# A change to a kernel

A Trainium2 kernel in raw Bass. Each change is traced through the code before it is run; then its result is given, and at the end why.

## The inputs

From the reference program:

~~~python
kernel_name = 'mk_cond_seq_d2_seqx_r2_87fb6e'
~~~

The reference program's inputs, by name, type and shape:

~~~text
x: float32 [8, 512, 512]
cond_2048: float32 [8, 1024]
mask_BxSx1_fk1: float32 [8, 512, 1]
mask_BxS_ik0: int32 [8, 512]
L0_cond_ln_w: float32 [512]
L0_cond_ln_b: float32 [512]
L0_cond_Wq: float32 [512, 512]
L0_cond_bq: float32 [512]
L0_cond_Wk: float32 [512, 512]
L0_cond_bk: float32 [512]
L0_cond_Wv: float32 [512, 512]
L0_cond_bv: float32 [512]
L0_cond_W_emb: float32 [1024, 1024]
L0_cond_b_emb: float32 [1024]
L0_cond_ln2_w: float32 [512]
L0_cond_ln2_b: float32 [512]
L0_cond_W_out: float32 [512, 512]
L0_cond_b_out: float32 [512]
L1_cond_norm_scale: float32 [512]
L1_cond_norm_bias: float32 [512]
L1_cond_Wq: float32 [512, 512]
L1_cond_bq: float32 [512]
L1_cond_Wk: float32 [512, 512]
L1_cond_bk: float32 [512]
L1_cond_Wv: float32 [512, 512]
L1_cond_bv: float32 [512]
L1_cond_film_emb_W: float32 [1024, 1024]
L1_cond_film_emb_b: float32 [1024]
L1_cond_film_norm_scale: float32 [512]
L1_cond_film_norm_bias: float32 [512]
L1_cond_film_out_W: float32 [512, 512]
L1_cond_film_out_b: float32 [512]
~~~

## The kernel

This version passes the check below. Parts that the changes do not touch are left out, as marked.

~~~python
from contextlib import ExitStack
import concourse.bass as bass
from concourse import mybir
P = 128
LAYERS = 2
B, S, D, E = 8, 512, 512, 1024
T = S // P
C = D // P
KE = E // P
UNITS = LAYERS * B
HEADS = (8, 16)
# ... lines 12 to 23 stand in the diff
ALU = mybir.AluOpType
ACT = mybir.ActivationFunctionType
AX_X = mybir.AxisListType.X
# ... lines 27 to 32 stand in the diff
assert len(SLOTS) % RING == 0
def order(u):
# ... lines 35 to 54 left out
        before, n = order(now)[place]
        if slot(before, n) == slot(name, i):
            return before.rstrip("'"), n, now + OFFSET[before.rstrip("'")] - (before == "O'")
def build(nc, x_d, emb_d, mask0_d, mask1_d, maskcol0_d, maskcol1_d, w_d, bias_d, wemb_d, cols_d, ident_d, blocks_d, out_d):
    with ExitStack() as ctx:
        def sb(name, shape, dt):
            return ctx.enter_context(nc.sbuf_tensor("sb_" + name, shape, dt))
        def sem(name):
            return ctx.enter_context(nc.semaphore(name))
        x = sb("x", [P, B * T, D], F32)
        w_hi = [sb(f"w_hi{i}", [P, C, D], F16) for i in range(5)]
        w_lo = [sb(f"w_lo{i}", [P, C, D], F16) for i in range(5)]
        w_stage = sb("w_stage", [P, C, D], F32)
        xh_or_h = sb("xh_or_h", [P, T, D], F32)
# ... lines 69 to 72 left out
        xt_hi = sb("xt_hi", [P, C, S], F16)
        xt_lo = sb("xt_lo", [P, C, S], F16)
        ht_hi = sb("ht_hi", [P, C, S], F16)
        ht_lo = sb("ht_lo", [P, C, S], F16)
        att = sb("att", [P, C, P], F32)
        tanh = sb("tanh", [P, 2, S], F32)
        mask_raw = sb("mask_raw", [P, S], F32)
        mask_add = sb("mask_add", [P, S], F32)
# ... lines 81 to 90 stand in the diff
        film_now = sb("film_now", [P, 4, C], F32)
        mask_cols = sb("mask_cols", [P, LAYERS, B, T], F32)
        mask_int = sb("mask_int", [P, B, T], I32)
        mask_now = sb("mask_now", [P, T], F32)
        emb = sb("emb", [P, KE, B], F32)
        emb_half = sb("emb_half", [P, KE, B], F32)
        emb_tanh = sb("emb_tanh", [P, KE, B], F32)
        film_f = sb("film_f", [P, 2 * C, B], F32)
        film_g = sb("film_g", [P, C, B], F32)
        film_s = sb("film_s", [P, C, B], F32)
        peak = sb("peak", [P, LAYERS, 8], F32)
        peak_all = sb("peak_all", [P, LAYERS, 8], F32)
        scale_up = sb("scale_up", [P, LAYERS, 8], F32)
# ... lines 104 to 112 stand in the diff
        k_shift = sb("k_shift", [P, C], F32)
        k_sum = sb("k_sum", [P, C], F32)
# ... lines 115 to 118 left out
        minus_half = sb("minus_half", [P, T], F32)
        x_stats = sb("x_stats", [P, T, 6], F32)
# ... lines 121 to 127 stand in the diff
        y_var = sb("y_var", [P, T], F32)
        y_rstd = sb("y_rstd", [P, T], F32)
        y_add = sb("y_add", [P, T], F32)
# ... lines 131 to 137 stand in the diff
            return x[:, bass.ds(b * T, T), :] if not isinstance(b, int) else x[:, b * T:b * T + T, :]
        def xt(b, t):
            return x[:, bass.ds(b * T + t, 1), :].squeeze(1) if not isinstance(b, int) else x[:, b * T + t, :]
        def batch(unit, layer):
            return unit - layer * B
        last_ht_hi, last_ht_lo = xt_hi, xt_lo
# ... lines 144 to 165 stand in the diff
        q_max_ready, q_centred, q_exp, q_summed, q_recip_ready = (
            sem("q_max_ready"), sem("q_centred"), sem("q_exp"), sem("q_summed"), sem("q_recip_ready"))
        x_stats_ready, x_mv_ready, x_var_ready, x_rstd_ready, x_affine_ready = (
# ... lines 169 to 179 stand in the diff
        @block.sync
        def _(sp):
            def load_mask(layer, b):
                src = (mask0_d, mask1_d)[layer]
                row = src[b:b + 1, :] if isinstance(b, int) else src[bass.ds(b, 1), :]
                dst = mask_raw[:] if layer == 0 else mask_raw[:].bitcast(I32)
                sp.dma_start(dst, row.broadcast_to([P, S])).then_inc(mask_loaded, 16)
# ... lines 187 to 208 stand in the diff
                    sp.wait_ge(mask_ready, u + 1)
                    load_mask(following, batch(u + 1, following))
                if back == 1:
                    sp.wait_ge(x_new, 4 * u)
                    store(batch(u - 1, 1))
# ... lines 214 to 216 left out
            def load_x(b, loaded):
                sp.dma_start(xu(b), x_d[b].rearrange("(t p) d -> p t d", p=P)).then_inc(loaded, 16)
# ... lines 219 to 224 left out
            sp.dma_start(mask_int[:], maskcol1_d).then_inc(cols_loaded, 16)
            sp.dma_start(emb[:], emb_d).then_inc(cols_loaded, 16)
            load_w(0, V_)
            load_mask(0, 0)
            load_w(0, Q_)
# ... lines 230 to 248 stand in the diff
            for t in range(T):
                sp.wait_ge(x_new, 4 * (UNITS - 1) + t + 1)
                sp.dma_start(out_d[B - 1, t * P:t * P + P, :], xt(B - 1, t)).then_inc(out_stored, 16)
            sp.wait_ge(out_stored, 16 * (B - 1 + T))
        @block.tensor
        def _(pe):
            def take_bank(name, i, u):
                before = previous_user(name, i, u)
                if before is not None:
                    stage, n, unit = before
                    pe.wait_ge(FREES[stage], 4 * unit + n + 1)
                return bank(name, i)
            def product(out, pairs):
                for n, (lhs, rhs) in enumerate(pairs):
                    last = nc.tensor.matmul(out, lhs, rhs, start=(n == 0), stop=(n == len(pairs) - 1))
# ... lines 264 to 283 stand in the diff
                    last = nc.tensor.transpose(out[:, j * P:j * P + P], source(i, j), ident[:])
                last.then_inc(done[name], 1)
            def turn_x(u):
                for i in range(C):
# ... lines 288 to 317 stand in the diff
                    pe.wait_ge(q_exp, 4 * u + i + 1)
                    turn("QT", i, u, lambda t, c: q[:, t, c * P:c * P + P])
                pe.wait_ge(att_ready, u + 1)
                for t in range(T):
                    pe.wait_ge(qt_ready, 4 * u + t + 1)
                    out = take_bank("Y", t, u)
                    for c in range(C):
# ... lines 325 to 347 stand in the diff
                    pe.wait_ge(k_normed, 4 * (batch(u, 1) + 1))
                for i in range(T):
# ... lines 350 to 358 stand in the diff
                    pe.wait_ge(att_ready, u)
                for c in range(C):
                    f = slice(c * P, c * P + P)
                    left, right = (kt_or_y, v) if front == 0 else (v, kt_or_y)
                    last = product(att_ps[:, c, :], [(left[:, t, f], right[:, t, f]) for t in range(T)])
                last.then_inc(att_summed, 1)
                if following is not None:
# ... lines 366 to 376 stand in the diff
                banks = [take_bank("YT", i, u) for i in range(C)]
                for t in range(T):
                    pe.wait_ge(yh_ready, 4 * (u - 1) + t + 1)
# ... lines 380 to 386 left out
                for c in range(C):
                    pe.wait_ge(ht_lo_ready, 4 * (u - 1) + c + 1)
                    for i in range(T):
# ... lines 390 to 392 left out
                        last = nc.tensor.matmul(banks[i], last_ht_lo[:, c, s], hi[:, c, :], start=False, stop=(c == C - 1))
# ... lines 394 to 410 stand in the diff
            step(UNITS - 1, 1, 1, None)
            last_step(UNITS, 1)
        @block.vector
        def _(dve):
            links = [0]
            def link(ins):
                links[0] += 1
                ins.then_inc(dve_chain, 1)
                dve.wait_ge(dve_chain, links[0])
# ... lines 420 to 422 left out
            def power(layer, n):
# ... lines 424 to 466 stand in the diff
                link(nc.vector.tensor_scalar(film_f[:, 0:C, :], film_f[:, 0:C, :], 1.0, None, ALU.add))
                link(nc.vector.tensor_tensor(film_g[:], film_f[:, 0:C, :], wide(LN2_W), ALU.mult))
                link(nc.vector.tensor_tensor(film_s[:], film_f[:, 0:C, :], wide(LN2_B), ALU.mult))
                link(nc.vector.tensor_tensor(film_s[:], film_s[:], film_f[:, C:2 * C, :], ALU.add))
                link(nc.vector.tensor_reduce(peak[:, layer, 4:5], film_g[:].rearrange("p c b -> p (c b)"), AX_X, ALU.max,
                                             apply_absolute_value=True))
# ... lines 473 to 489 left out
            def x_statistics(unit, layer):
# ... lines 491 to 495 left out
                wait_here(x_stats_ready, 4 * (unit + 1), 4)
                for t in range(T):
                    nc.vector.bn_aggr(x_mean_var[:, t, :], x_stats[:, t, :]).then_inc(x_mv_ready, 1)
                dve.wait_ge(x_mv_ready, 4 * (unit + 1))
# ... lines 500 to 512 stand in the diff
                    dve.wait_ge(x_biased, unit + 1)
                    b = batch(unit, back)
                    for t in tiles:
                        dve.wait_ge(done["O"], 4 * unit + t + 1)
                        nc.vector.scalar_tensor_tensor(out=xt(b, t), in0=bank("O", t), scalar=down_o[:, back:back + 1],
                                                       in1=xt(b, t), op0=ALU.mult, op1=ALU.add).then_inc(x_new, 1)
                if back is not None:
                    dve.wait_ge(y_rstd_ready, u)
                    nc.vector.scalar_tensor_tensor(out=y_add[:], in0=y_mean_var[:, :, 0], scalar=-1.0, in1=y_rstd[:],
                                                   op0=ALU.mult, op1=ALU.mult).then_inc(y_affine_ready, 1)
# ... lines 523 to 528 stand in the diff
                    if front == 0:
                        nc.vector.tensor_scalar(mask_add[:], mask_raw[:], 1.0, mask_scale[:], ALU.subtract, ALU.mult
# ... lines 531 to 538 left out
                    for i in range(C):
                        wait_here(done["K"], 4 * u + i + 1, i)
# ... lines 541 to 560 stand in the diff
                    dve.wait_ge(k_exp, 4 * (u + 1))
# ... lines 562 to 567 left out
                if back is not None:
                    for c in range(C):
                        dve.wait_ge(film_read, 4 * (u - 1) + c + 1)
                        nc.vector.scalar_tensor_tensor(out=xh_or_h[:, c, :], in0=tanh[:, c % 2, :], scalar=1.0,
# ... lines 572 to 596 stand in the diff
                    by_head = lambda a: a.rearrange("p (h e) -> p h e", h=heads)
                    wide = lambda a: a.unsqueeze(2).broadcast_to([P, heads, D // heads])
                    for t in range(T):
                        dve.wait_ge(done["Q"], 4 * u + t + 1)
                        nc.vector.scalar_tensor_tensor(out=q[:, t, :], in0=bank("Q", t), scalar=scale_down[:, front, Q_:Q_ + 1],
                                                       in1=bias_q[front][:], op0=ALU.mult, op1=ALU.add).then_inc(q_biased, 1)
                        dve.wait_ge(q_biased, 4 * u + t + 1)
                        nc.vector.tensor_reduce(q_max[:, t, 0:heads], by_head(q[:, t, :]), AX_X, ALU.max).then_inc(q_max_ready, 1)
# ... lines 605 to 612 stand in the diff
                    if front == 0:
                        for c in range(C):
                            last = nc.vector.scalar_tensor_tensor(out=att[:, c, :], in0=att_ps[:, c, :],
                                                                  scalar=k_recip[:, c:c + 1], in1=blocks[:, 0, :],
                                                                  op0=ALU.mult, op1=ALU.mult)
                    else:
# ... lines 619 to 628 stand in the diff
                    dve.wait_ge(q_summed, 4 * (u + 1))
# ... lines 630 to 636 left out
                if front is not None:
# ... lines 638 to 649 left out
                    dve.wait_ge(y_mv_ready, 4 * (u + 1))
# ... lines 651 to 689 stand in the diff
            with dve.Fori(B + 1, UNITS - 1) as u:
                step(u, 1, 1, 1)
# ... lines 692 to 694 left out
        def _(act):
            def split_high(layer, m):
                act.wait_ge(w_scale_ready, 4 * layer + m + 1)
                if layer == 1 and m != K_:
# ... lines 699 to 717 stand in the diff
                    nc.scalar.copy((ht_hi if front is not None else last_ht_hi)[:, c, :], xh_or_h[:, c, :]).then_inc(ht_hi_ready, 1)
                if back is not None:
# ... lines 720 to 730 left out
                if back is not None:
                    act.wait_ge(film_now_ready, u)
                    for c in range(C):
# ... lines 734 to 736 left out
                        nc.scalar.activation(tanh[:, c % 2, :], bank("YT", c), ACT.Tanh, bias=film_now[:, 1, c:c + 1],
                                             scale=film_now[:, 0, c:c + 1])
                        nc.scalar.activation(xh_or_h[:, c, :], bank("YT", c), ACT.Identity, bias=film_now[:, 3, c:c + 1],
                                             scale=film_now[:, 2, c:c + 1]).then_inc(film_read, 1)
                        if c and front is None:
# ... lines 742 to 749 stand in the diff
                        act.wait_ge(done["KT"], 4 * u + t + 1)
                        nc.scalar.activation(kt_or_y[:, t, :], bank("KT", t), ACT.Copy, scale=mask_now[:, t:t + 1]
                                             ).then_inc(kt_ready, 1)
                if following is not None:
                    normalise_x(u + 1, following, u if back is not None else None)
                if front is not None:
                    for t in range(T):
# ... lines 757 to 767 stand in the diff
                        nc.scalar.copy(k_or_qt[:, t, :], bank("QT", t)).then_inc(qt_ready, 1)
                if prep == 1:
                    split_high(1, Q_)
# ... lines 771 to 784 stand in the diff
                step(u, 1, 1, 1)
# ... lines 786 to 788 left out
        def _(pool):
# ... lines 790 to 795 stand in the diff
                nc.gpsimd.tensor_tensor(xu(b), xu(b), bias_o[layer][:].unsqueeze(1).broadcast_to([P, T, D]), ALU.add
                                        ).then_inc(x_biased, 1)
# ... lines 798 to 803 stand in the diff
            def step(u, front, back, following, prep=None):
# ... lines 805 to 812 stand in the diff
                    hi, lo = (ht_hi, ht_lo) if front is not None else (last_ht_hi, last_ht_lo)
                    for c in range(C):
# ... lines 815 to 836 stand in the diff
            pool.wait_ge(row_bias_loaded[1], 48)
# ... lines 838 to 882 left out
~~~

## The check

Each version is built for the chip and then run in the instruction-level simulator with its race detector on. The run must end, and the outputs must be finite and agree with the reference within bounds. A version can fail by a data race, a semaphore race, a deadlock, NaN or inf, wrong values, a read of memory that it has not written, or a refusal by the build. The simulator fills memory that was never written with NaN and refuses most reads of bytes that still belong to an earlier tile. The race detector takes semaphore waits and drains, with what follows from them, as order. Queue order serves between TensorE's matmuls and transposes, except in the row-tile case below; on another engine it does not order a compute instruction's write after an earlier compute instruction's read, whatever the distance. It also counts as data races, when nothing orders them, two engines on one PSUM bank and 32-partition quadrant, reads included; two matmuls from different row tiles of one tiling mode into one bank and quadrant; and two Pool instructions in which different Q7 cores both read or both write the same 16 partitions, the cores being counted from each operand's start partition. A wait on an engine's compute instruction covers its earlier compute instructions. Most reads of SBUF or PSUM bytes last written under another tensor's name are refused, padding included.

## Change 1, to the kernel above

~~~diff
--- before.py
+++ after.py
@@ -12,12 +12,11 @@
 EPS = 1e-5
 RING = 6
 UP = 2.0**13
-X_SCALE = 2.0**11
 NORM_MAX = float(D) ** 0.5 * 1.001
 MASK_ADD = 1e6
 MASKED_OUT = -3e38
 EXP_BITS = 0x7F800000
-TINY = 2.0**-60
+TINY = 2.0**-38
 F32 = mybir.dt.float32
 F16 = mybir.dt.float16
 I32 = mybir.dt.int32
@@ -27,6 +26,7 @@
 RMAX = bass.bass_isa.ReduceOp.max
 LN_W, LN_B, B_K, LN2_W, LN2_B, B_EMB = 0, 4, 8, 12, 16, 20
 COLS = 28
+LN = 7
 STAGES = [("K", 0), ("YT", -1), ("V", 0), ("KT", 0), ("Q", 0), ("XT", 1), ("O", -1), ("QT", 0), ("Y", 0)]
 OFFSET = dict(STAGES)
 SLOTS = [(name, i) for name, _ in STAGES for i in range(4)]
@@ -81,10 +81,9 @@
         bias_q = [sb(f"bias_q{i}", [P, D], F32) for i in range(LAYERS)]
         bias_v = [sb(f"bias_v{i}", [P, D], F32) for i in range(LAYERS)]
         bias_o = [sb(f"bias_o{i}", [P, D], F32) for i in range(LAYERS)]
-        bias_k = sb("bias_k", [P, LAYERS, C], F32)
         wemb = sb("wemb", [P, 2, KE, P], F32)
         cols = sb("cols", [P, LAYERS, COLS], F32)
-        lnb_wide = sb("lnb_wide", [P, C, P], F32)
+        ln_now = sb("ln_now", [P, LAYERS, 2, C], F32)
         ident = sb("ident", [P, P], F32)
         blocks = sb("blocks", [P, LAYERS, P], F32)
         film = [sb(f"film{i}", [P, B, 4, C], F32) for i in range(LAYERS)]
@@ -104,9 +103,6 @@
         scale_down = sb("scale_down", [P, LAYERS, 8], F32)
         down_o = sb("down_o", [P, LAYERS], F32)
         mask_scale = sb("mask_scale", [P, 1], F32)
-        row_peak = sb("row_peak", [P, C], F32)
-        w_scale = sb("w_scale", [P, C], F32)
-        ones = sb("ones", [P, C], F32)
         warm = sb("warm", [P, 1], F32)
         k_max = sb("k_max", [P, C], F32)
         k_top = sb("k_top", [P, C], F32)
@@ -121,7 +117,6 @@
         x_mean_var = sb("x_mean_var", [P, T, 2], F32)
         x_var = sb("x_var", [P, T], F32)
         x_rstd = sb("x_rstd", [P, T], F32)
-        x_mul = sb("x_mul", [P, T], F32)
         x_add = sb("x_add", [P, T], F32)
         y_stats = sb("y_stats", [P, T, 6], F32)
         y_mean_var = sb("y_mean_var", [P, T, 2], F32)
@@ -131,7 +126,7 @@
         spare = sb("spare", [P, 6], F32)
         ring = [ctx.enter_context(nc.psum_tensor(f"ring{i}", [P, 512], F32)) for i in range(RING)]
         att_ps = ctx.enter_context(nc.psum_tensor("att_ps", [P, C, P], F32))
-        prep_ps = ctx.enter_context(nc.psum_tensor("prep_ps", [P, 512], F32))
+        film_ps = ctx.enter_context(nc.psum_tensor("film_ps", [P, 2 * C * B], F32))
         def bank(name, i):
             return ring[slot(name, i)][:]
         def xu(b):
@@ -144,22 +139,24 @@
         K_, V_, Q_, O_ = range(4)
         HELD = ((0, 1, 2, 3), (4, 0, 1, 2))
         stages = ((w_stage, kt_or_y, v, w_stage), (w_stage,) * 4)
+        wemb0 = x[:, 4 * T:8 * T, :].rearrange("p (k h) d -> p k (h d)", k=KE)
         x0_loaded, x1_loaded, x_loaded = sem("x0_loaded"), sem("x1_loaded"), sem("x_loaded")
         cols_loaded = sem("cols_loaded")
         row_bias_loaded = [sem(f"row_bias_loaded{i}") for i in range(LAYERS)]
         w_loaded = [sem(f"w_loaded{i}") for i in range(4)]
+        wemb0_loaded = sem("wemb0_loaded")
         wemb_loaded = [sem(f"wemb_loaded{i}") for i in range(2)]
         mask_loaded = sem("mask_loaded")
         out_stored = sem("out_stored")
         done = {name: sem("pe_" + name) for name, _ in STAGES}
         att_summed = sem("att_summed")
-        bias_summed, film_summed = sem("bias_summed"), sem("film_summed")
+        film_summed = sem("film_summed")
         k_masked, film_read, v_ready, kt_ready = sem("k_masked"), sem("film_read"), sem("v_ready"), sem("kt_ready")
-        q_biased, xt_lo_ready, x_new, qt_ready = sem("q_biased"), sem("xt_lo_ready"), sem("x_new"), sem("qt_ready")
+        q_biased, xn_ready, x_new, qt_ready = sem("q_biased"), sem("xn_ready"), sem("x_new"), sem("qt_ready")
         y_ready = sem("y_ready")
-        FREES = {"K": k_masked, "YT": film_read, "V": v_ready, "KT": kt_ready, "Q": q_biased, "XT": xt_lo_ready,
+        FREES = {"K": k_masked, "YT": film_read, "V": v_ready, "KT": kt_ready, "Q": q_biased, "XT": xn_ready,
                  "O": x_new, "QT": qt_ready, "Y": y_ready}
-        att_ready, bias_read, film_ps_read = sem("att_ready"), sem("bias_read"), sem("film_ps_read")
+        att_ready, film_ps_read = sem("att_ready"), sem("film_ps_read")
         mask_ready, mask_now_ready, film_now_ready = sem("mask_ready"), sem("mask_now_ready"), sem("film_now_ready")
         k_normed = sem("k_normed")
         k_top_ready, k_shift_ready, k_exp, k_recip_ready = sem("k_top_ready"), sem("k_shift_ready"), sem("k_exp"), sem("k_recip_ready")
@@ -169,11 +166,13 @@
             sem("x_stats_ready"), sem("x_mv_ready"), sem("x_var_ready"), sem("x_rstd_ready"), sem("x_affine_ready"))
         y_stats_ready, y_mv_ready, y_var_ready, y_rstd_ready, y_affine_ready = (
             sem("y_stats_ready"), sem("y_mv_ready"), sem("y_var_ready"), sem("y_rstd_ready"), sem("y_affine_ready"))
-        xh_ready, yh_ready, xt_hi_ready = sem("xh_ready"), sem("yh_ready"), sem("xt_hi_ready")
+        xh_ready, yh_ready = sem("xh_ready"), sem("yh_ready")
+        xt_hi_ready, xt_lo_ready = sem("xt_hi_ready"), sem("xt_lo_ready")
         h_ready, ht_hi_ready, ht_lo_ready, x_biased = sem("h_ready"), sem("ht_hi_ready"), sem("ht_lo_ready"), sem("x_biased")
         w_peak, w_peak_all, w_scale_ready, w_hi_ready, w_ready = (
             sem("w_peak"), sem("w_peak_all"), sem("w_scale_ready"), sem("w_hi_ready"), sem("w_ready"))
         film_peak, film_peak_all = sem("film_peak"), sem("film_peak_all")
+        ln_peak, ln_peak_all, ln_ready = sem("ln_peak"), sem("ln_peak_all"), sem("ln_ready")
         consts_ready, emb_tanh_ready, emb_ready = sem("consts_ready"), sem("emb_tanh_ready"), sem("emb_ready")
         dve_chain = sem("dve_chain")
         block = ctx.enter_context(nc.Block())
@@ -187,22 +186,18 @@
             def load_w(layer, m):
                 if (layer, m) == (0, O_):
                     sp.wait_ge(w_ready, 1)
-                    sp.wait_ge(bias_summed, 1)
-                elif (layer, m) == (1, K_):
-                    sp.wait_ge(w_ready, 4)
                 elif layer:
                     sp.wait_ge(w_ready, 4 * layer + m)
-                    sp.wait_ge(bias_summed, 3 * layer + m)
                 sp.dma_start(stages[layer][m][:], w_d[layer][m].rearrange("(c p) n -> p c n", p=P)).then_inc(w_loaded[m], 16)
             def load_row_biases(layer):
                 for dst, src in zip((bias_v, bias_q, bias_o), bias_d[layer]):
                     sp.dma_start(dst[layer][:], src.rearrange("(a d) -> a d", a=1).broadcast_to([P, D])).then_inc(
                         row_bias_loaded[layer], 16)
-            def load_wemb(layer):
-                for j in range(2 * C):
-                    if layer or j >= 2:
-                        sp.wait_ge(film_summed, 2 * C * layer + j - 1)
-                    sp.dma_start(wemb[:, j % 2], wemb_d[layer].rearrange("(k p) n -> p k n", p=P)[:, :, j * P:j * P + P]
+            def load_wemb1(js):
+                for j in js:
+                    if j >= 2:
+                        sp.wait_ge(film_summed, 2 * C + j - 1)
+                    sp.dma_start(wemb[:, j % 2], wemb_d[1].rearrange("(k p) n -> p k n", p=P)[:, :, j * P:j * P + P]
                                  ).then_inc(wemb_loaded[j % 2], 16)
             def step(u, back, following):
                 if following is not None:
@@ -230,19 +225,23 @@
             load_row_biases(0)
             load_x(1, x1_loaded)
             load_w(0, O_)
-            for b in range(2, B):
+            sp.dma_start(wemb0, wemb_d[0].rearrange("(k p) n -> p k n", p=P)).then_inc(wemb0_loaded, 16)
+            load_row_biases(1)
+            for b in range(2, 4):
                 load_x(b, x_loaded)
-            load_row_biases(1)
+            load_wemb1(range(2))
+            step(0, None, 0)
+            sp.wait_ge(film_summed, 2 * C)
+            for b in range(4, B):
+                load_x(b, x_loaded)
             load_w(1, K_)
-            step(0, None, 0)
-            load_wemb(0)
             with sp.Fori(1, B - 1) as u:
                 step(u, 0, 0)
             step(B - 1, 0, 1)
             for m in (V_, Q_, O_):
                 load_w(1, m)
             step(B, 0, 1)
-            load_wemb(1)
+            load_wemb1(range(2, 2 * C))
             with sp.Fori(B + 1, UNITS - 1) as u:
                 step(u, 1, 1)
             step(UNITS - 1, 1, None)
@@ -264,20 +263,24 @@
                 return last
             def split_pairs(lhs_hi, lhs_lo, rhs_hi, rhs_lo):
                 return [p for c in range(C) for p in ((lhs_hi(c), rhs_hi(c)), (lhs_hi(c), rhs_lo(c)), (lhs_lo(c), rhs_hi(c)))]
-            def project_features(name, u, m, layer):
+            def nothing(i):
+                pass
+            def project_features(name, u, m, layer, between=nothing):
                 hi, lo = w_hi[HELD[layer][m]], w_lo[HELD[layer][m]]
                 for i in range(C):
                     f = slice(i * P, i * P + P)
                     out = take_bank(name, i, u)
                     product(out, split_pairs(lambda c: hi[:, c, f], lambda c: lo[:, c, f],
                                              lambda c: xt_hi[:, c, :], lambda c: xt_lo[:, c, :])).then_inc(done[name], 1)
-            def project_tokens(name, u, m, layer, a_hi, a_lo, tiles=range(T)):
+                    between(i)
+            def project_tokens(name, u, m, layer, a_hi, a_lo, tiles=range(T), between=nothing):
                 hi, lo = w_hi[HELD[layer][m]], w_lo[HELD[layer][m]]
                 for i in tiles:
                     s = slice(i * P, i * P + P)
                     out = take_bank(name, i, u)
                     product(out, split_pairs(lambda c: a_hi[:, c, s], lambda c: a_lo[:, c, s],
                                              lambda c: hi[:, c, :], lambda c: lo[:, c, :])).then_inc(done[name.rstrip("'")], 1)
+                    between(i)
             def turn(name, i, u, source):
                 out = take_bank(name, i, u)
                 for j in range(4):
@@ -288,30 +291,20 @@
                     if i == 0:
                         pe.wait_ge(xh_ready, 4 * (u + 2))
                     turn("XT", i, u, lambda c, t: xh_or_h[:, t, c * P:c * P + P])
-            def sum_bias(layer, m):
-                pe.wait_ge(w_loaded[m], 16 * (layer + 1))
-                n = 3 * layer + m
-                if m == V_:
-                    pe.wait_ge(consts_ready, 2 + layer)
-                if n:
-                    pe.wait_ge(bias_read, n)
-                if layer and m == K_:
-                    pe.wait_ge(film_ps_read, layer)
-                w = stages[layer][m]
-                if m == K_:
-                    for i in range(C):
-                        last = product(prep_ps[:, i:i + 1], [
-                            (w[:, c, i * P:i * P + P], cols[:, layer, LN_B + c:LN_B + c + 1]) for c in range(C)])
-                else:
-                    last = product(prep_ps[:], [(lnb_wide[:, c, :], w[:, c, :]) for c in range(C)])
-                last.then_inc(bias_summed, 1)
-            def sum_film(layer):
-                if layer == 0:
-                    pe.wait_ge(emb_ready, 1)
-                pe.wait_ge(bias_read, 3 * (layer + 1))
-                for j in range(2 * C):
-                    pe.wait_ge(wemb_loaded[j % 2], 16 * (C * layer + j // 2 + 1))
-                    product(prep_ps[:, j * B:j * B + B], [(wemb[:, j % 2, k, :], emb[:, k, :]) for k in range(KE)]
+            def sum_film(layer, js):
+                if js[0] == 0:
+                    if layer == 0:
+                        pe.wait_ge(emb_ready, 1)
+                        pe.wait_ge(wemb0_loaded, 16)
+                    else:
+                        pe.wait_ge(film_ps_read, 1)
+                for j in js:
+                    if layer == 0:
+                        w = wemb0[:, :, j * P:j * P + P]
+                    else:
+                        pe.wait_ge(wemb_loaded[j % 2], 16 * (j // 2 + 1))
+                        w = wemb[:, j % 2]
+                    product(film_ps[:, j * B:j * B + B], [(w[:, k, :], emb[:, k, :]) for k in range(KE)]
                             ).then_inc(film_summed, 1)
             def attend(u):
                 for i in range(T):
@@ -325,23 +318,23 @@
                         last = nc.tensor.matmul(out[:, c * P:c * P + P], k_or_qt[:, t, c * P:c * P + P], att[:, c, :],
                                                 start=True, stop=True)
                     last.then_inc(done["Y"], 1)
-            def step(u, front, back, following, prep=None):
-                first = prep == "first" or (isinstance(u, int) and u == 0)
+            def step(u, front, back, following, first=False):
+                def film_after(n):
+                    def between(i):
+                        if i % 2:
+                            sum_film(front, [n + i // 2])
+                    return between if first and front else nothing
                 pe.wait_ge(xt_lo_ready, 4 * (u + 1))
                 if first:
                     pe.wait_ge(w_ready, 4 * front + K_ + 1)
-                project_features("K", u, K_, front)
-                if prep == 1:
-                    sum_bias(1, K_)
-                if isinstance(u, int) and u == 0:
-                    sum_bias(0, Q_)
+                project_features("K", u, K_, front, film_after(0))
                 if back is not None:
                     pe.wait_ge(yh_ready, 4 * u)
                     for i in range(C):
                         turn("YT", i, u, lambda c, t: kt_or_y[:, t, c * P:c * P + P])
                 if first:
                     pe.wait_ge(w_ready, 4 * front + V_ + 1)
-                project_tokens("V", u, V_, front, xt_hi, xt_lo)
+                project_tokens("V", u, V_, front, xt_hi, xt_lo, between=film_after(2))
                 if front == 0:
                     pe.wait_ge(k_exp, 4 * (u + 1))
                 else:
@@ -350,9 +343,7 @@
                     turn("KT", i, u, lambda t, c: k_or_qt[:, c, t * P:t * P + P])
                 if first:
                     pe.wait_ge(w_ready, 4 * front + Q_ + 1)
-                project_tokens("Q", u, Q_, front, xt_hi, xt_lo)
-                if prep == 1:
-                    sum_bias(1, V_)
+                project_tokens("Q", u, Q_, front, xt_hi, xt_lo, between=film_after(4))
                 pe.wait_ge(kt_ready, 4 * (u + 1))
                 pe.wait_ge(v_ready, 4 * (u + 1))
                 if not isinstance(u, int) or u:
@@ -366,11 +357,12 @@
                     turn_x(u)
                 else:
                     attend(u)
+                if first and front == 0:
+                    sum_film(0, range(2 * C))
                 if back is not None:
                     pe.wait_ge(ht_lo_ready, 4 * u)
-                    project_tokens("O", u, O_, back, ht_hi, ht_lo, range(T if following is not None else T - 1))
-                if prep == 1:
-                    sum_bias(1, Q_)
+                    project_tokens("O", u, O_, back, ht_hi, ht_lo, range(T if following is not None else T - 1),
+                                   film_after(6))
                 if following is not None:
                     attend(u)
             def last_step(u, layer):
@@ -394,17 +386,13 @@
                         if c == C - 1:
                             last.then_inc(done["O"], 1)
             pe.wait_ge(cols_loaded, 96)
-            sum_bias(0, K_)
             turn_x(-1)
-            sum_bias(0, V_)
-            step(0, 0, None, 0)
-            sum_film(0)
+            step(0, 0, None, 0, first=True)
             pe.wait_ge(w_ready, O_ + 1)
             with pe.Fori(1, B - 1) as u:
                 step(u, 0, 0, 0)
-            step(B - 1, 0, 0, 1, prep=1)
-            step(B, 1, 0, 1, prep="first")
-            sum_film(1)
+            step(B - 1, 0, 0, 1)
+            step(B, 1, 0, 1, first=True)
             pe.wait_ge(w_ready, 4 + O_ + 1)
             with pe.Fori(B + 1, UNITS - 1) as u:
                 step(u, 1, 1, 1)
@@ -424,43 +412,51 @@
                 at = (slice(None), layer, slice(n, n + 1))
                 link(nc.vector.tensor_scalar(scale_down[at].bitcast(I32), peak_all[at].bitcast(I32), EXP_BITS, None, ALU.bitwise_and))
                 link(nc.vector.tensor_scalar(scale_up[at].bitcast(I32), scale_down[at].bitcast(I32), EXP_BITS, None, ALU.bitwise_xor))
-            def read_bias(layer, m):
-                dve.wait_ge(bias_summed, 3 * layer + m + 1)
-                if m == K_:
-                    ins = nc.vector.tensor_tensor(bias_k[:, layer, :], prep_ps[:, 0:C], cols[:, layer, B_K:B_K + C], ALU.add)
-                else:
-                    dve.wait_ge(row_bias_loaded[layer], 48)
-                    row = (None, bias_v, bias_q)[m][layer]
-                    ins = nc.vector.tensor_tensor(row[:], prep_ps[:], row[:], ALU.add)
-                ins.then_inc(bias_read, 1)
             def find_peak(layer, m):
                 dve.wait_ge(w_loaded[m], 16 * (layer + 1))
-                link(nc.vector.tensor_reduce(row_peak[:], stages[layer][m][:], AX_X, ALU.max, apply_absolute_value=True))
-                if m != O_:
-                    link(nc.vector.tensor_tensor(row_peak[:], row_peak[:], cols[:, layer, LN_W:LN_W + C], ALU.mult))
-                link(nc.vector.tensor_reduce(peak[:, layer, m:m + 1], row_peak[:], AX_X, ALU.max, apply_absolute_value=True))
-                nc.vector.tensor_scalar(peak[:, layer, m:m + 1], peak[:, layer, m:m + 1], TINY, None, ALU.max).then_inc(w_peak, 1)
+                at = peak[:, layer, m:m + 1]
+                link(nc.vector.tensor_reduce(at, stages[layer][m][:].rearrange("p c n -> p (c n)"), AX_X, ALU.max,
+                                             apply_absolute_value=True))
+                nc.vector.tensor_scalar(at, at, TINY, None, ALU.max).then_inc(w_peak, 1)
             def find_scale(layer, m):
                 dve.wait_ge(w_peak_all, 4 * layer + m + 1)
                 power(layer, m)
-                up = scale_up[:, layer, m:m + 1]
-                weights = ones[:] if m == O_ else cols[:, layer, LN_W:LN_W + C]
-                nc.vector.tensor_scalar(w_scale[:], weights, up, UP, ALU.mult, ALU.mult).then_inc(w_scale_ready, 1)
-                down = scale_down[:, layer, m:m + 1]
-                link(nc.vector.tensor_scalar(down, down, 0.5 / UP if m == O_ else 0.5 / UP / X_SCALE, None, ALU.mult))
+                up, down = scale_up[:, layer, m:m + 1], scale_down[:, layer, m:m + 1]
+                nc.vector.tensor_scalar(up, up, UP, None, ALU.mult).then_inc(w_scale_ready, 1)
+                if m == O_:
+                    link(nc.vector.tensor_scalar(down, down, 0.5 / UP, None, ALU.mult))
+                else:
+                    link(nc.vector.tensor_scalar(down, down, 0.5 / UP, scale_down[:, layer, LN:LN + 1], ALU.mult, ALU.mult))
                 if layer == 0 and m == K_:
-                    link(nc.vector.tensor_scalar(mask_scale[:], up, UP * X_SCALE, MASK_ADD, ALU.mult, ALU.mult))
+                    dve.wait_ge(w_scale_ready, 1)
+                    link(nc.vector.tensor_scalar(mask_scale[:], up, scale_up[:, layer, LN:LN + 1], MASK_ADD, ALU.mult, ALU.mult))
             def split_low(layer, m):
                 for c in range(C):
                     dve.wait_ge(w_hi_ready, 4 * (4 * layer + m) + c + 1)
                     last = nc.vector.scalar_tensor_tensor(out=w_lo[HELD[layer][m]][:, c, :], in0=stages[layer][m][:, c, :],
-                                                          scalar=w_scale[:, c:c + 1], in1=w_hi[HELD[layer][m]][:, c, :],
+                                                          scalar=scale_up[:, layer, m:m + 1], in1=w_hi[HELD[layer][m]][:, c, :],
                                                           op0=ALU.mult, op1=ALU.subtract)
                 last.then_inc(w_ready, 1)
+            def ln_peaks(layer):
+                for n, at in ((4, LN_W), (5, LN_B)):
+                    link(nc.vector.tensor_reduce(peak[:, layer, n:n + 1], cols[:, layer, at:at + C], AX_X, ALU.max,
+                                                 apply_absolute_value=True))
+                at = peak[:, layer, LN:LN + 1]
+                link(nc.vector.scalar_tensor_tensor(out=at, in0=peak[:, layer, 4:5], scalar=NORM_MAX,
+                                                    in1=peak[:, layer, 5:6], op0=ALU.mult, op1=ALU.add))
+                nc.vector.tensor_scalar(at, at, TINY, None, ALU.max).then_inc(ln_peak, 1)
+            def ln_scales(layer):
+                dve.wait_ge(ln_peak_all, layer + 1)
+                power(layer, LN)
+                up, down = scale_up[:, layer, LN:LN + 1], scale_down[:, layer, LN:LN + 1]
+                link(nc.vector.tensor_scalar(up, up, UP, None, ALU.mult))
+                link(nc.vector.tensor_scalar(down, down, 0.5 / UP, None, ALU.mult))
+                nc.vector.tensor_scalar(ln_now[:, layer, 0, :], cols[:, layer, LN_W:LN_W + C], up, None, ALU.mult).then_inc(ln_ready, 1)
+                nc.vector.tensor_scalar(ln_now[:, layer, 1, :], cols[:, layer, LN_B:LN_B + C], up, None, ALU.mult).then_inc(ln_ready, 1)
             def prepare_film(layer):
                 wide = lambda at: cols[:, layer, at:at + C].unsqueeze(2).broadcast_to([P, C, B])
                 dve.wait_ge(film_summed, 2 * C * (layer + 1))
-                ins = nc.vector.tensor_tensor(film_f[:], prep_ps[:, 0:2 * C * B].rearrange("p (j b) -> p j b", b=B),
+                ins = nc.vector.tensor_tensor(film_f[:], film_ps[:, 0:2 * C * B].rearrange("p (j b) -> p j b", b=B),
                                               cols[:, layer, B_EMB:B_EMB + 2 * C].unsqueeze(2).broadcast_to([P, 2 * C, B]), ALU.add)
                 ins.then_inc(film_ps_read, 1)
                 dve.wait_ge(film_ps_read, layer + 1)
@@ -500,13 +496,8 @@
                 nc.vector.tensor_scalar(x_var[:], x_mean_var[:, :, 1], EPS, None, ALU.add).then_inc(x_var_ready, 1)
             def x_affine(unit):
                 dve.wait_ge(x_rstd_ready, unit + 1)
-                nc.vector.tensor_scalar(x_mul[:], x_rstd[:], X_SCALE, None, ALU.mult).then_inc(x_affine_ready, 1)
-                nc.vector.scalar_tensor_tensor(out=x_add[:], in0=x_mean_var[:, :, 0], scalar=-X_SCALE, in1=x_rstd[:],
+                nc.vector.scalar_tensor_tensor(out=x_add[:], in0=x_mean_var[:, :, 0], scalar=-1.0, in1=x_rstd[:],
                                                op0=ALU.mult, op1=ALU.mult).then_inc(x_affine_ready, 1)
-            def x_low_part(unit):
-                for c in range(C):
-                    dve.wait_ge(xt_hi_ready, 4 * unit + c + 1)
-                    nc.vector.tensor_tensor(xt_lo[:, c, :], bank("XT", c), xt_hi[:, c, :], ALU.subtract).then_inc(xt_lo_ready, 1)
             def step(u, front, back, following, prep=None):
                 u_is_first = isinstance(u, int) and u == 0
                 def residual(tiles, unit):
@@ -523,6 +514,8 @@
                     b = batch(u - 1, back)
                     src = film[back][:, b] if isinstance(b, int) else film[back][:, bass.ds(b, 1)].squeeze(1)
                     nc.vector.tensor_copy(film_now[:], src).then_inc(film_now_ready, 1)
+                if front is None:
+                    residual(range(T - 1), u - 2)
                 if front is not None:
                     heads = HEADS[front]
                     dve.wait_ge(mask_loaded, 16 * (u + 1))
@@ -541,20 +534,20 @@
                         nc.vector.tensor_tensor_reduce(k_or_qt[:, i, :], bank("K", i), mask_add[:],
                                                        scale_down[:, front, K_:K_ + 1], -3.4e38, ALU.add, ALU.max,
                                                        k_max[:, i:i + 1]).then_inc(k_masked, 1)
+                    bias_k = cols[:, front, B_K:B_K + C]
                     dve.wait_ge(k_masked, 4 * (u + 1))
-                    nc.vector.tensor_tensor(k_top[:], k_max[:], bias_k[:, front, :], ALU.add).then_inc(k_top_ready, 1)
+                    nc.vector.tensor_tensor(k_top[:], k_max[:], bias_k, ALU.add).then_inc(k_top_ready, 1)
                     dve.wait_ge(k_top_ready, u + 1)
-                    nc.vector.tensor_tensor(k_shift[:], bias_k[:, front, :], k_top[:], ALU.subtract).then_inc(k_shift_ready, 1)
-                if prep:
-                    find_peak(1, K_ if prep == 1 else O_)
+                    nc.vector.tensor_tensor(k_shift[:], bias_k, k_top[:], ALU.subtract).then_inc(k_shift_ready, 1)
+                if prep == 1:
+                    find_peak(1, K_)
                 if u_is_first:
                     split_low(0, V_)
-                    read_bias(0, V_)
                     find_peak(0, Q_)
                 if following is not None:
                     x_statistics(u + 1, following)
-                if prep:
-                    find_scale(1, K_ if prep == 1 else O_)
+                if prep == 1:
+                    find_scale(1, K_)
                 if u_is_first:
                     find_scale(0, Q_)
                 if front is not None:
@@ -572,25 +565,24 @@
                                                        in1=xh_or_h[:, c, :], op0=ALU.add, op1=ALU.mult).then_inc(h_ready, 1)
                         if front is None and c == 1:
                             residual((T - 1,), u - 2)
-                if prep:
-                    split_low(1, K_ if prep == 1 else O_)
-                if prep == 1:
-                    read_bias(1, K_)
+                    if front is None:
+                        residual(range(T), u - 1)
+                if prep == 1:
+                    split_low(1, K_)
                 if u_is_first:
                     split_low(0, Q_)
-                    read_bias(0, Q_)
                     find_peak(0, O_)
                 if front is not None:
                     for t in range(T):
                         dve.wait_ge(done["V"], 4 * u + t + 1)
                         nc.vector.scalar_tensor_tensor(out=v[:, t, :], in0=bank("V", t), scalar=scale_down[:, front, V_:V_ + 1],
                                                        in1=bias_v[front][:], op0=ALU.mult, op1=ALU.add).then_inc(v_ready, 1)
-                if prep == 1:
-                    find_peak(1, V_)
+                if prep:
+                    find_peak(1, V_ if prep == 1 else O_)
                 if following is not None:
                     x_affine(u + 1)
-                if prep == 1:
-                    find_scale(1, V_)
+                if prep:
+                    find_scale(1, V_ if prep == 1 else O_)
                 if u_is_first:
                     find_scale(0, O_)
                 if front is not None:
@@ -605,8 +597,8 @@
                         dve.wait_ge(q_max_ready, 4 * u + t + 1)
                         nc.vector.tensor_tensor(by_head(q[:, t, :]), by_head(q[:, t, :]), wide(q_max[:, t, 0:heads]),
                                                 ALU.subtract).then_inc(q_centred, 1)
-                    if prep == 1:
-                        split_low(1, V_)
+                    if prep:
+                        split_low(1, V_ if prep == 1 else O_)
                     if u_is_first:
                         split_low(0, O_)
                     dve.wait_ge(att_summed, u + 1)
@@ -619,10 +611,6 @@
                         last = nc.vector.tensor_tensor(att[:], att_ps[:], blocks[:, 1:2, :].broadcast_to([P, C, P]), ALU.mult)
                     last.then_inc(att_ready, 1)
                 if following is not None:
-                    x_low_part(u + 1)
-                if prep == 1:
-                    read_bias(1, V_)
-                if front is not None:
                     for t in range(T):
                         dve.wait_ge(q_exp, 4 * u + t + 1)
                         nc.vector.tensor_reduce(q_sum[:, t, 0:heads], by_head(q[:, t, :]), AX_X, ALU.add).then_inc(q_summed, 1)
@@ -651,39 +639,33 @@
                     nc.vector.tensor_scalar(y_var[:], y_mean_var[:, :, 1], EPS, None, ALU.add).then_inc(y_var_ready, 1)
                 if prep == 1:
                     split_low(1, Q_)
-                    read_bias(1, Q_)
-                if back is not None and following is None:
-                    residual(range(T if front is None else T - 1), u - 1)
-            def widen_ln_b(layer):
-                nc.vector.tensor_copy(lnb_wide[:], cols[:, layer, LN_B:LN_B + C].unsqueeze(2).broadcast_to([P, C, P])
-                                      ).then_inc(consts_ready, 1)
             nc.vector.memset(minus_half[:], -0.5).then_inc(consts_ready, 1)
-            nc.vector.memset(ones[:], 1.0)
             dve.wait_ge(x0_loaded, 16)
             x_statistics(0, 0)
             dve.wait_ge(cols_loaded, 96)
-            widen_ln_b(0)
+            ln_peaks(0)
             x_affine(0)
+            ln_scales(0)
             find_peak(0, K_)
             link(nc.vector.tensor_scalar(mask_cols[:, 1], mask_int[:], 1.0, None, ALU.not_equal))
             link(nc.vector.tensor_scalar(emb_half[:], emb[:], 0.5, None, ALU.mult))
             find_scale(0, K_)
-            x_low_part(0)
             split_low(0, K_)
             find_peak(0, V_)
             find_scale(0, V_)
-            read_bias(0, K_)
             dve.wait_ge(emb_tanh_ready, 1)
             nc.vector.scalar_tensor_tensor(out=emb[:], in0=emb_tanh[:], scalar=1.0, in1=emb_half[:], op0=ALU.add, op1=ALU.mult
                                            ).then_inc(emb_ready, 1)
+            dve.wait_ge(row_bias_loaded[0], 48)
             dve.wait_ge(x1_loaded, 16)
             step(0, 0, None, 0)
+            ln_peaks(1)
             prepare_film(0)
+            ln_scales(1)
+            dve.wait_ge(row_bias_loaded[1], 48)
             dve.wait_ge(x_loaded, 16 * (B - 2))
             with dve.Fori(1, B - 1) as u:
                 step(u, 0, 0, 0)
-            dve.wait_ge(bias_summed, 3)
-            widen_ln_b(1)
             step(B - 1, 0, 0, 1, prep=1)
             step(B, 1, 0, 1, prep=2)
             prepare_film(1)
@@ -699,19 +681,25 @@
                     act.wait_ge(done[("K", "V", "Q")[HELD[1][m]]], 4 * B)
                 for c in range(C):
                     nc.scalar.activation(w_hi[HELD[layer][m]][:, c, :], stages[layer][m][:, c, :], ACT.Copy,
-                                         scale=w_scale[:, c:c + 1]).then_inc(w_hi_ready, 1)
+                                         scale=scale_up[:, layer, m:m + 1]).then_inc(w_hi_ready, 1)
             def normalise_x(unit, layer, after_h):
                 b = batch(unit, layer)
-                act.wait_ge(x_affine_ready, 2 * (unit + 1))
+                act.wait_ge(x_affine_ready, unit + 1)
                 if after_h is not None:
                     act.wait_ge(ht_lo_ready, 4 * after_h)
+                elif unit:
+                    act.wait_ge(xt_lo_ready, 4 * unit)
                 for t in range(T):
                     nc.scalar.activation(xh_or_h[:, t, :], xt(b, t), ACT.Identity, bias=x_add[:, t:t + 1],
-                                         scale=x_mul[:, t:t + 1]).then_inc(xh_ready, 1)
-            def x_high_part(unit):
+                                         scale=x_rstd[:, t:t + 1]).then_inc(xh_ready, 1)
+            def turned_x(unit, layer):
+                act.wait_ge(done["XT"], 4 * (unit + 1))
                 for c in range(C):
-                    act.wait_ge(done["XT"], 4 * unit + c + 1)
-                    nc.scalar.copy(xt_hi[:, c, :], bank("XT", c)).then_inc(xt_hi_ready, 1)
+                    nc.scalar.activation(xh_or_h[:, c, :], bank("XT", c), ACT.Identity, bias=ln_now[:, layer, 1, c:c + 1],
+                                         scale=ln_now[:, layer, 0, c:c + 1]).then_inc(xn_ready, 1)
+                for c in range(C):
+                    act.wait_ge(xn_ready, 4 * unit + c + 1)
+                    nc.scalar.copy(xt_hi[:, c, :], xh_or_h[:, c, :]).then_inc(xt_hi_ready, 1)
             def step(u, front, back, following, prep=None):
                 def high(c):
                     act.wait_ge(h_ready, 4 * (u - 1) + c + 1)
@@ -742,8 +730,8 @@
                             high(c - 1)
                     for c in range(C) if front is not None else (C - 1,):
                         high(c)
-                if prep:
-                    split_high(1, K_ if prep == 1 else O_)
+                if prep == 1:
+                    split_high(1, K_)
                 if front is not None:
                     act.wait_ge(mask_now_ready, u + 1)
                     for t in range(T):
@@ -757,11 +745,11 @@
                         act.wait_ge(q_centred, 4 * u + t + 1)
                         nc.scalar.activation(q[:, t, :], q[:, t, :], ACT.Exp).then_inc(q_exp, 1)
                 if following is not None:
-                    x_high_part(u + 1)
+                    turned_x(u + 1, following)
                 if isinstance(u, int) and u == 0:
                     split_high(0, O_)
-                if prep == 1:
-                    split_high(1, V_)
+                if prep:
+                    split_high(1, V_ if prep == 1 else O_)
                 if front is not None:
                     for t in range(T):
                         act.wait_ge(done["QT"], 4 * u + t + 1)
@@ -771,14 +759,16 @@
             act.wait_ge(consts_ready, 1)
             nc.scalar.activation(warm[:], minus_half[:, 0:1], ACT.Tanh)
             normalise_x(0, 0, None)
-            x_high_part(0)
             split_high(0, K_)
+            act.wait_ge(ln_ready, 2)
+            turned_x(0, 0)
             act.wait_ge(cols_loaded, 96)
             nc.scalar.activation(emb_tanh[:], emb[:], ACT.Tanh, scale=0.5).then_inc(emb_tanh_ready, 1)
             split_high(0, V_)
             step(0, 0, None, 0)
             with act.Fori(1, B - 1) as u:
                 step(u, 0, 0, 0)
+            act.wait_ge(ln_ready, 4)
             step(B - 1, 0, 0, 1, prep=1)
             step(B, 1, 0, 1, prep=2)
             with act.Fori(B + 1, UNITS - 1) as u:
@@ -790,6 +780,10 @@
             def x_power(unit):
                 pool.wait_ge(x_var_ready, unit + 1)
                 nc.gpsimd.tensor_tensor(x_rstd[:], x_var[:], minus_half[:], ALU.pow).then_inc(x_rstd_ready, 1)
+            def x_low_part(unit):
+                for c in range(C):
+                    pool.wait_ge(xt_hi_ready, 4 * unit + c + 1)
+                    nc.gpsimd.tensor_tensor(xt_lo[:, c, :], xh_or_h[:, c, :], xt_hi[:, c, :], ALU.subtract).then_inc(xt_lo_ready, 1)
             def add_bias(unit, layer):
                 b = batch(unit, layer)
                 pool.wait_ge(xh_ready, 4 * (unit + 1))
@@ -798,6 +792,9 @@
             def prepare_w(layer, m):
                 pool.wait_ge(w_peak, 4 * layer + m + 1)
                 nc.gpsimd.partition_all_reduce(peak_all[:, layer, m:m + 1], peak[:, layer, m:m + 1], P, RMAX).then_inc(w_peak_all, 1)
+            def prepare_ln(layer):
+                pool.wait_ge(ln_peak, layer + 1)
+                nc.gpsimd.partition_all_reduce(peak_all[:, layer, LN:LN + 1], peak[:, layer, LN:LN + 1], P, RMAX).then_inc(ln_peak_all, 1)
             def prepare_film(layer):
                 pool.wait_ge(film_peak, layer + 1)
                 nc.gpsimd.partition_all_reduce(peak_all[:, layer, 6:7], peak[:, layer, 6:7], P, RMAX).then_inc(film_peak_all, 1)
@@ -805,8 +802,8 @@
                 if back is not None:
                     pool.wait_ge(y_var_ready, u)
                     nc.gpsimd.tensor_tensor(y_rstd[:], y_var[:], minus_half[:], ALU.pow).then_inc(y_rstd_ready, 1)
-                if prep:
-                    prepare_w(1, K_ if prep == 1 else O_)
+                if prep == 1:
+                    prepare_w(1, K_)
                 if following is not None:
                     x_power(u + 1)
                 if back is not None:
@@ -815,22 +812,27 @@
                         pool.wait_ge(ht_hi_ready, 4 * (u - 1) + c + 1)
                         nc.gpsimd.tensor_tensor(lo[:, c, :], xh_or_h[:, c, :], hi[:, c, :], ALU.subtract
                                                 ).then_inc(ht_lo_ready, 1)
-                if prep == 1:
-                    prepare_w(1, V_)
+                if prep:
+                    prepare_w(1, V_ if prep == 1 else O_)
                 if following is not None:
                     add_bias(u + 1, following)
+                    x_low_part(u + 1)
                 if prep == 1:
                     prepare_w(1, Q_)
             pool.wait_ge(consts_ready, 1)
             x_power(0)
+            prepare_ln(0)
             prepare_w(0, K_)
+            x_low_part(0)
             prepare_w(0, V_)
             prepare_w(0, Q_)
             x_power(1)
-            prepare_w(0, O_)
             pool.wait_ge(row_bias_loaded[0], 48)
             add_bias(0, 0)
+            prepare_w(0, O_)
             add_bias(1, 0)
+            x_low_part(1)
+            prepare_ln(1)
             prepare_film(0)
             with pool.Fori(1, B - 1) as u:
                 step(u, 0, 0, 0)
~~~

### Trace

1. The diff, in its order.
 - Constants: `X_SCALE` goes, `TINY` becomes 2^-38, and `LN = 7` is added.
 - Buffers: `bias_k`, `lnb_wide`, `row_peak`, `w_scale`, `ones` and `x_mul` go. `ln_now` is added, `prep_ps` becomes `film_ps`, and `wemb0` views rows 16 to 31 of `x`.
 - Semaphores: `bias_summed` and `bias_read` go. `xn_ready`, `ln_peak`, `ln_peak_all`, `ln_ready` and `wemb0_loaded` arrive, and `FREES["XT"]` is now `xn_ready`.
 - SP: weight-load waits shrink, `wemb0` comes in one DMA, and x loads 4 to 7 move behind `film_summed`.
 - PE: `sum_bias` goes, and `sum_film` interleaves through `between`.
 - DVE: scales are per matrix, `ln_peaks` and `ln_scales` are added, `x_low_part` leaves, the tail `residual` calls move, and the guard before the `q_sum` loop changes.
 - ACT: `turned_x` applies the LN weight and bias after the transpose.
 - Pool: `x_low_part` and `prepare_ln` are added.

2. Scales. `power` makes `scale_down` = 2^k and `scale_up` = 2·2^-k. Then up = 2^14·2^-k and down = 2^-14·2^k, a product of 1. A scaled element stays below 2^15, which fits fp16. With peaks at `TINY`, each up is 2^52, so `mask_scale` is about 2^104·10^6, near 2^124, which is finite. The in-place `up` write increments `w_scale_ready`, and `mask_scale` waits for 1 before reading it. `ln_scales(0)` stands before `find_scale(0, K_)` and its links cover `scale_down[..., LN]`. The arithmetic closes.

3. Does `wemb0` collide with x? The view is 16·512 = 8192 floats, as 8 by 1024, which matches KE by 2·C·P. SP loads only units 0 to 3 at first, then `sp.wait_ge(film_summed, 2 * C)` means 8 before units 4 to 7. PE runs all eight layer-0 products in step 0, and DVE waits for `x_loaded` 96 before step 1. That closes the aliasing.

4. Is `xh_or_h` overwritten too early? `turned_x` waits `done["XT"]` for 4·(unit+1), so all four transposes have read the normalised tile. Each `xt_hi` copy waits `xn_ready`, and Pool waits `xt_hi_ready`. In step 0, `normalise_x(1, 0, None)` waits `xt_lo_ready` 4. With a back layer, the film writes depend on YT, which PE issues after its wait for `xt_lo_ready` 4·(u+1) and after K. The later normalise waits `ht_lo_ready`. The old `xt_hi` is protected because PE issued Q before XT. These accesses are ordered.

5. `x_rstd` is now read by ACT. Pool reaches the next `x_power` only after `add_bias` waits `xh_ready` 4·(unit+1). At start `x_low_part(0)` supplies that order through `xt_hi_ready`. The next `x_add` write follows the next `x_rstd_ready`, so that reuse closes too.

6. Start order. Pool does `prepare_ln(0)`, `prepare_w(0, K_)`, `x_low_part(0)`, `prepare_w(0, V_)`. DVE supplies the first two peaks and scales; ACT can split K and then turn x; Pool then serves V. No cycle appears. Stage Q aliases `v`: its reads in `split_low(0, Q_)` precede the linked waits of `find_peak(0, O_)`, and those waits come before DVE writes `v`.

7. Film for layer 1. In step B, `film_after` gives j 0,1 in K; 2,3 in V; 4,5 in Q; 6,7 in O. Blocks 0 and 1 are loaded early, and SP loads j=2 after `film_summed` reaches 9. SP's step B needs only early mask work, so the PE wait can be met. `film_ps` has bank 7, after six ring banks and `att_ps`; its rewrite waits `film_ps_read` 1.

8. Residual at the tail. The old step 15 handled O tiles 0 to 2 at its end. The new step 16 handles them with `residual(range(T - 1), u - 2)`, then tile 3, then unit 15's four. That gives `x_new` 4·16 = 64 at the end, with no missing tile. SP's final `x_new` waits of 61 to 64 agree, provided step 16 is reached.

9. Now the q hunk in DVE. Before the change `if following is not None:` held only `x_low_part(u + 1)`, and a separate `if front is not None:` held the `q_sum` loop. The diff deletes the body, the `prep` lines and that second guard, but keeps the first. The result reads `if following is not None:` directly above `for t in range(T):` with `dve.wait_ge(q_exp, ...)`, the `tensor_reduce` into `q_sum` and `dve.wait_ge(q_summed, 4 * (u + 1))`. Is there a step with a front and no following unit?

10. Run the guard. Step 0 has front 0 and following 0: the loop runs and `q_summed` reaches 4. A middle step, u = 8, has front 1 and following 1: it reaches 36. Unit 14 brings it to 60. The last fronted step is u = 15, front 1, back 1, following None, as the PE call `step(UNITS - 1, 1, 1, None)` shows. The loop is skipped, so `q_summed` stays 60 and the unit-15 sums are never made.

11. The consumer. Lines 630 to 636 and 638 to 649 are left out. The first group follows the q sums and, by the `q_recip_ready` name, is where their reciprocal would sit. The next `if front is not None:` still runs for u = 15, and its Y work leads to `y_mv_ready` 4·(u+1) = 64. PE still produces QT and Y, because `q_exp` and `att_ready` arrive. If the reciprocal is under the changed guard, `q_recip_ready` misses its unit-15 increment; a Y read guarded by that semaphore never passes. If its wait too is in the skipped group, unit 14's reciprocal would scale unit 15 and give finite wrong values.

12. Weighing. The missing sums of unit 15 are certain on every schedule. The dedicated `q_recip_ready` semaphore and the code's habit of waiting just before use point to DVE stopping in step 15, then SP waiting for `x_new` 61. The printed lines do not settle where that wait stands, so wrong values are the second possibility. The forecast is a deadlock at the last unit.

Verdict before the run: it deadlocks (chance of passing: 4 in 100).

### Result

The version deadlocked.

~~~text
DeadlockException: Deadlock detected!
simulate(): machine quiescent with 38 timeline(s) still parked — deadlock:
  core 0 I-159: parked on SemWait { wait: SyncWait { sync_type: semaphore, id: 132, ant_name: Some("x_new"), wait_mode: sem_ge_imm, wait_value: Some(60), wait_reg: None }, receive_overhead_ns: 0 }
  core 0 I-2353: parked on SemWait { wait: SyncWait { sync_type: semaphore, id: 134, ant_name: Some("y_ready"), wait_mode: sem_ge_imm, wait_value: Some(61), wait_reg: None }, receive_overhead_ns: 29 }
  core 0 I-3693: parked on SemWait { wait: SyncWait { sync_type: semaphore, id: 149, ant_name: Some("q_recip_ready"), wait_mode: sem_ge_imm, wait_value: Some(16), wait_reg: None }, receive_overhead_ns: 11 }
  core 0 I-4380: parked on SemWait { wait: SyncWait { sync_type: semaphore, id: 159, ant_name: Some("y_affine_ready"), wait_mode: sem_ge_imm, wait_value: Some(16), wait_reg: None }, receive_overhead_ns: 8 }
~~~

## Trying a fix

Steps 9 to 11 found it: the retained `following` guard skips unit 15's `q_sum` work. Hence `q_recip_ready` likely never reaches 16, and `y_ready` 61, `y_affine_ready` 16 and `x_new` 60 stall behind it. The guard must test `front`.

~~~diff
--- before.py
+++ after.py
@@ -611,5 +611,5 @@
                         last = nc.vector.tensor_tensor(att[:], att_ps[:], blocks[:, 1:2, :].broadcast_to([P, C, P]), ALU.mult)
                     last.then_inc(att_ready, 1)
-                if following is not None:
+                if front is not None:
                     for t in range(T):
                         dve.wait_ge(q_exp, 4 * u + t + 1)
~~~

Unit 15 now makes its four sums, so `q_summed` reaches 64 and the reciprocal that likely follows can run. Steps with a following unit emit the same code as before, and step 16 has no front, so it still skips the loop. No buffer or semaphore is added. The remaining risk is the tail, never yet run: the moved `residual` calls of step 16 must free the O banks and bring `x_new` to 64, as the counts suggest. Chance of passing: 91 in 100.

The patched version passed the check.

The run confirms that, with the guard on `front`, the program ends within bounds, tail included; the patched version was not run on a chip. The patch cures the fault: unit 15's sums are made instead of a wait being loosened. It gives up no part of the change and adds no order where a following unit exists. The lines of the reciprocal are left out, and the try called its place only likely. The two versions differ in that guard alone, and the wait for `q_recip_ready` 16 ends only in the patched one, so the runs bear the guess out.

## Why change 1 failed

The deciding rule comes from the code: a wait above what the increments that the program makes add up to cannot end. Before the change, the `q_sum` loop had its own guard, `if front is not None:`, apart from the one over `x_low_part(u + 1)`, so the last fronted step ran it. A chip would hang too (not run): the hang guide of the Trainium skill lists unsatisfiable semaphore waits among the causes.

The trace in hindsight. The forecast of a deadlock was right. Step 9 decided it by comparing the guard before and after, and step 10 ran it for unit 15.

Step 12 is false in one value: "then SP waiting for `x_new` 61". The message gives 60. Step 8 itself places unit 14's tiles in step 16, so `x_new` stands at 4·14 = 56 and SP stops earlier, at `sp.wait_ge(x_new, 4 * u)` in step 15.

Step 11 rested on left-out lines for the reciprocal and its wait, and step 12 leaned on the semaphore's name and the code's habit. The result settles the outcome: an engine is parked on the unit-15 reciprocal, so the wrong-value branch did not occur. Step 8's count for the tail holds as well: the patched version reaches the end, which needs `x_new` at 64. No second fault showed.

To carry over. When a change deletes a block between two guards, read which guard now heads the lines that remain, and run it for each kind of step in which the two guards differ. Here that is the last step that has a front unit, where there is no following one.
